# A change to a kernel

A Trainium2 kernel in raw Bass. Each change is traced through the code before it is run; then its result is given, and at the end why.

## The inputs

From the reference program:

~~~python
kernel_name = 'mk_perceiver_d1_seqx_r8_3fe034'
~~~

The reference program's inputs, by name, type and shape:

~~~text
x: float32 [128, 32, 128]
ctx_1024: float32 [128, 257, 128]
mask_BxS_bf1: bool [128, 32]
L0_xattn_attn_norm_w: float32 [2, 128]
L0_xattn_Wq: float32 [2, 128, 1024]
L0_xattn_Wk: float32 [2, 128, 1024]
L0_xattn_Wv: float32 [2, 128, 1024]
L0_xattn_Wo: float32 [2, 1024, 128]
L0_xattn_bo: float32 [2, 128]
L0_xattn_cross_norm_w: float32 [2, 128]
L0_xattn_cWq: float32 [2, 128, 1024]
L0_xattn_cWk: float32 [2, 128, 1024]
L0_xattn_cWv: float32 [2, 128, 1024]
L0_xattn_cWo: float32 [2, 1024, 128]
L0_xattn_cbo: float32 [2, 128]
L0_xattn_ff_norm_w: float32 [2, 128]
L0_xattn_ff_w1: float32 [2, 128, 512]
L0_xattn_ff_b1: float32 [2, 512]
L0_xattn_ff_w2: float32 [2, 512, 128]
L0_xattn_ff_b2: float32 [2, 128]
L0_xattn_norm_out_w: float32 [128]
L0_xattn_proj_w: float32 [128, 128]
L0_xattn_proj_b: float32 [128]
L0_attn_Wq: float32 [128, 128]
L0_attn_Wk: float32 [128, 128]
L0_attn_Wv: float32 [128, 128]
L0_attn_Wo: float32 [128, 128]
L0_ffn_wq: float32 [128, 128]
L0_ffn_bq: float32 [128]
L0_ffn_wk: float32 [128, 128]
L0_ffn_bk: float32 [128]
L0_ffn_wv: float32 [128, 128]
L0_ffn_bv: float32 [128]
L0_ffn_wo: float32 [128, 128]
L0_ffn_bo: float32 [128]
L0_ffn_ln1_g: float32 [128]
L0_ffn_ln1_b: float32 [128]
L0_ffn_ln2_g: float32 [128]
L0_ffn_ln2_b: float32 [128]
L0_ffn_wr: float32 [128, 8]
L0_ffn_w1: float32 [8, 128, 512]
L0_ffn_b1: float32 [8, 512]
L0_ffn_w2: float32 [8, 512, 128]
L0_ffn_b2: float32 [8, 128]
~~~

## The kernel

This version passes the check below. Parts that the changes do not touch are left out, as marked.

~~~python
from contextlib import ExitStack, contextmanager
import numpy as np
import concourse.bass as bass
from concourse import mybir
F32 = mybir.dt.float32
U8 = mybir.dt.uint8
ALU = mybir.AluOpType
ACT = mybir.ActivationFunctionType
AX = mybir.AxisListType
P = 128
B, S, D = 128, 32, 128
BT = P // S
NT = B // BT
LAYERS = 2
NH, DH, ROT = 16, 64, 32
NG = 4
HG = NH // NG
SK = 257
# ... lines 19 to 26 left out
def in_eights(eng, body):
    with eng.Fori(0, NT // 8) as u:
        for j in range(8):
            body(8 * u + j)
def in_pairs(eng, count, tile):
    with eng.Fori(0, count // 2 - 1) as u:
        tile(2 * u, 0, False)
# ... lines 34 to 39 stand in the diff
    def go(self, ins):
        self.n += 1
        ins.then_inc(self.sem, 1)
    def __call__(self, ins):
        self.go(ins)
        self.eng.wait_ge(self.sem, self.base + self.n)
class Core:
    def __init__(self, nc, dram, stack):
        self.nc, self.dram, self.stack = nc, dram, stack
        self.PS = stack.enter_context(nc.psum_tensor("PS", [P, 8, 512], F32))
        self.X = self.buffer(stack, "X", [P, NT, D])
        self.ident = self.buffer(stack, "ident", [P, P])
# ... lines 52 to 54 left out
        self.rstd = self.buffer(stack, "rstd", [P, NT, 1])
        self.x_tiles = dram["x"].rearrange("(t b) s d -> (b s) t d", b=BT)
    def sem(self, name):
        self.sems.append(self.nc.alloc_semaphore(name=name))
# ... lines 59 to 74 left out
        self.core = core
# ... lines 76 to 107 left out
def build(nc, dram):
    with ExitStack() as top:
        core = Core(nc, dram, top)
# ... lines 111 to 122 left out
        HB = core.buffer(top, "HB", [P, NT, D])
# ... lines 124 to 136 left out
def normalise(core, dst, src, name):
    nc, done = core.nc, core.sem(name)
# ... lines 139 to 145 left out
def heads(width, g):
    per = P // width
    first = g % per + 4 * per * (g // per)
    return range(first, first + 4 * per, per)
def perceiver(core, st):
    nc, dram = core.nc, core.dram
    def buf(name, shape, dt=F32):
        return core.buffer(st, name, shape, dt)
# ... lines 154 to 156 left out
    W = {n: buf("w_" + n, [P, NH * ROT]) for n in ("sqR", "skR", "sqN", "skN", "cqR", "ckR")}
# ... lines 158 to 184 left out
    with nc.Fori(0, LAYERS) as l:
        with ExitStack() as tmp:
# ... lines 187 to 200 left out
            with nc.Block() as block:
                @block.sync
                def _(sp):
                    for dst, src in loads:
                        sp.dma_start(dst, src).then_inc(loaded, 16)
# ... lines 206 to 233 left out
class Rope:
    def __init__(self, nc, step, raw, keep, cos, sin, out, swap):
        self.nc, self.step, self.raw, self.keep, self.cos, self.sin, self.out, self.swap = (
            nc, step, raw, keep, cos, sin, out, swap)
    def first(self):
        self.step.go(self.nc.vector.tensor_tensor(self.keep, self.raw, self.cos, ALU.mult))
        self.step(self.nc.vector.stream_shuffle(self.raw, self.raw, self.swap))
    def second(self):
        self.step(self.nc.vector.tensor_tensor(self.raw, self.raw, self.sin, ALU.mult))
        return self.nc.vector.tensor_tensor(self.out, self.raw, self.keep, ALU.add)
# ... lines 244 to 268 stand in the diff
            SCj = SC.rearrange("p (m j) -> p m j", j=S)
            flat = lambda a: a[:].rearrange("p g n -> p (g n)")
            def per_row(v):
                return v[:].unsqueeze(2).to_broadcast([P, NG * BT, S])
            with nc.Block() as block:
                @block.gpsimd
                def _(pool):
                    nc.gpsimd.memset(QD[:], 0.0).then_inc(s["zeroed"], 1)
                    with pool.Fori(0, NT) as n:
                        pool.wait_ge(s["k_turned"], 2 * n + 2)
                        nc.gpsimd.tensor_copy(allow[:, 0, :], mask_bytes[:, n, :]).then_inc(s["pool_steps"], 1)
                        pool.wait_ge(s["pool_steps"], n + 1)
                        pool.sem_inc(s["held"], 1)
                        nc.gpsimd.tensor_scalar(forbid[:], allow[:], -1.0, BIG, ALU.add,
# ... lines 283 to 291 stand in the diff
                            dve.wait_ge(s["rot_ready"], 2 * n + k + 1)
                            if k == 1:
                                dve.wait_ge(s["q_turned"], n + 1)
                            bc = lambda a: tables[a][:, 0:S].unsqueeze(1).to_broadcast([P, NG * BT, S])
                            rope = Rope(nc, step, view(PS[:, k, :]), view(keep[:]), bc(c), bc(i), view(flat(QR)),
                                        SWAP_HALVES)
                            rope.first()
                            if k == 0:
                                rope.second().then_inc(s["q_turned"], 1)
                                continue
                            step(nc.vector.tensor_tensor(rope.raw, rope.raw, rope.sin, ALU.mult))
                            for pair in range(2):
                                r = slice(64 * pair, 64 * pair + 64)
                                nc.vector.tensor_tensor(K[r, :, pair, :],
# ... lines 306 to 347 stand in the diff
                            nc.scalar.activation(K[r, :, pair, :], PS[r, 3, :].rearrange("p (g n) -> p g n", g=NG),
                                                 ACT.Copy).then_inc(s["k_plain_kept"], 1)
                    def rotated(n):
                        act.wait_ge(s["q_turned"], n + 1)
                        for h in range(HG):
# ... lines 353 to 398 stand in the diff
                                        PS[64 * pair:64 * pair + 64, 4, g * P + b * S:g * P + (b + 1) * S],
# ... lines 400 to 429 stand in the diff
        names = ("h_ready", "hT_ready", "hT_kept", "rot_ready", "q_turned", "q_rot_spread", "q_plain_ready",
                 "q_plain_kept", "ctxT_ready", "ctxT_kept", "last_kept", "k_ready", "k_turned", "scores_ready",
                 "top_ready", "exp_done", "inverse_ready", "pT_ready", "pT_kept", "u_ready", "last_part_ready",
                 "u_normed", "uT_ready", "uT_kept", "out_ready", "x_added", "dve_steps", "zeroed", "held")
        self.sems = {n: core.sem("cross_" + n) for n in names}
        self.sems["ctx_loaded"] = [core.sem(f"cross_ctx_loaded{b}") for b in range(BT)]
    def run(self, W, VO, QK, norm_row, bias_row, tables, last_rows_T):
        core, nc, PS, X, s = self.core, self.core.nc, self.core.PS, self.core.X, self.sems
        NS = BT * NG
        NK = 2 * BT
        KEEP_Q, KEEP_K, ADD = 3, 3, 1
        TILE_STEPS = NK * KEEP_K + KEEP_Q + ADD
        ctx = core.dram["ctx"]
        with ExitStack() as st:
            def buf(name, shape):
                return core.buffer(st, "cross_" + name, shape)
            H, HT = buf("H", [P, D]), buf("HT", [P, P])
# ... lines 447 to 454 left out
            PR = [buf(f"PR{i}", [P, SK]) for i in range(4)]
            PT = [buf(f"PT{i}", [P, 2, P]) for i in range(2)]
            last_part = [buf(f"last_part{i}", [P, D]) for i in range(2)]
            U = [buf(f"U{i}", [P, D]) for i in range(2)]
            UT = buf("UT", [P, NH, BT, S])
            minus_top, total, inverse = buf("minus_top", [P, NS]), buf("total", [P, NS]), buf("inverse", [P, NS])
            def pair(src):
                return tables[src][:].unsqueeze(1).to_broadcast([P, 2, SK])
# ... lines 463 to 474 stand in the diff
                    def load(t, b):
                        row = BT * t + b
                        sp.dma_start(C[b][:], ctx[row, 0:2 * P, :].rearrange("(c p) d -> p c d", p=P))\
# ... lines 478 to 482 left out
                    with sp.Fori(0, NT - 1) as t:
                        for b in range(BT):
                            sp.wait_ge(s["u_normed"], t * NS + NG * (b + 1))
                            load(t + 1, b)
                @block.gpsimd
                def _(pool):
# ... lines 489 to 495 left out
                    def tile(n, parity, first, last):
                        for q in range(NS):
                            b, g = divmod(q, NG)
                            if g == 0:
                                pool.wait_ge(s["ctx_loaded"][b], 32 * n + 32)
                            if g == 2 and not (last and b + 2 >= BT):
                                last_column(n, b + 2)
                            pool.wait_ge(s["inverse_ready"], NS * n + q + 1)
                            wait(pool, "u_normed", NS * n + q - 1)
                            pool.sem_inc(s["held"], 1)
                            nc.gpsimd.tensor_scalar(last_part[q % 2][:], last_bc[b][:], PR[q % 4][:, SK - 1:SK],
                                                    inverse[:, q:q + 1], ALU.mult, ALU.mult)\
# ... lines 508 to 514 stand in the diff
                        nc.vector.scalar_tensor_tensor(H[:], X[:, n, :], core.rstd[:, n, :], norm_row[:],
                                                       ALU.mult, ALU.mult).then_inc(s["h_ready"], 1)
                    def key_rope(step, b, half):
                        return Rope(nc, step, PS[:, 0:2, 0:SK], keep[:], pair("cos_k"), pair("sin_k"),
                                    KR[b % 2][:, 2 * half:2 * half + 2, :], SWAP_HALVES)
                    def keys_first(step, n, b, half):
                        dve.wait_ge(s["k_ready"], NK * n + 2 * b + half + 1)
                        wait(dve, "k_turned", NK * n + 2 * b + half)
                        key_rope(step, b, half).first()
                    def keys_second(step, n, b, half):
                        key_rope(step, b, half).second().then_inc(s["k_turned"], 1)
# ... lines 526 to 530 left out
                    def add_out(step, n):
                        dve.wait_ge(s["out_ready"], n + 1)
                        nc.vector.tensor_tensor(X[:, n, :], X[:, n, :], PS[:, 6, 0:D], ALU.add)\
                          .then_inc(s["x_added"], 1)
                        dve.wait_ge(s["x_added"], n + 1)
                        step.go(nc.vector.tensor_tensor(X[:, n, :], X[:, n, :], bias_row[:], ALU.add))
                    def tile(n, parity, first, last):
                        step = Steps(dve, s["dve_steps"], 2 * KEEP_K + KEEP_Q + n * TILE_STEPS - (0 if first else ADD))
                        for q in range(NS + 2 * last):
                            b, g = divmod(q, NG)
                            if q < NS:
# ... lines 542 to 549 stand in the diff
                                nc.vector.reciprocal(inverse[:, r:r + 1], total[:, r:r + 1])\
                                  .then_inc(s["inverse_ready"], 1)
                            if q >= 2 or not first:
                                r = (q - 2) % NS
                                dve.wait_ge(s["u_ready"], NS * n + q - 1)
                                dve.wait_ge(s["last_part_ready"], NS * n + q - 1)
                                dve.wait_ge(s["inverse_ready"], NS * n + q - 1)
                                wait(dve, "uT_ready", NS * n + q - 3)
# ... lines 558 to 563 stand in the diff
                                add_out(step, n - 1)
                            if q == 8 and not last:
                                dve.wait_ge(s["rot_ready"], n + 2)
                                query_rope(step, 6).first()
                            if q == 9 and not last:
                                query_rope(step, 6).second().then_inc(s["q_turned"], 1)
                        assert step.n == TILE_STEPS - ADD * first - (2 * KEEP_K + KEEP_Q) * last
                    step = Steps(dve, s["dve_steps"], 0)
                    hidden(0)
                    keys_first(step, 0, 0, 0)
                    keys_second(step, 0, 0, 0)
                    dve.wait_ge(s["rot_ready"], 1)
                    query_rope(step, 5).first()
# ... lines 577 to 583 stand in the diff
                    def keep_ctxT(n, b):
                        act.wait_ge(s["ctxT_ready"], BT * n + b + 1)
                        nc.scalar.activation(ctxT[:, b % BT, 0:2 * P], PS[:, 6, 0:2 * P],
                                             ACT.Copy).then_inc(s["ctxT_kept"], 1)
                    def keep_hT(n, bank):
                        act.wait_ge(s["hT_ready"], n + 1)
                        nc.scalar.activation(HT[:], PS[:, bank, 0:P], ACT.Copy).then_inc(s["hT_kept"], 1)
# ... lines 591 to 595 left out
                    def spread(n, parity, h):
                        act.wait_ge(s["q_turned"], n + 1)
# ... lines 598 to 600 left out
                    def tile(n, parity, first, last):
                        for q in range(NS + 3 * last):
                            b, g = divmod(q, NG)
                            if q < NS:
                                act.wait_ge(s["top_ready"], NS * n + q + 1)
                                wait(act, "pT_ready", NS * n + q - 3)
                                wait(act, "last_part_ready", NS * n + q - 3)
                                nc.scalar.activation(PR[q % 4][:], PS[:, 2 + q % 2, 0:SK], ACT.Exp,
                                                     bias=minus_top[:, q:q + 1],
                                                     accum_out=total[:, q:q + 1]).then_inc(s["exp_done"], 1)
                            if (1 <= q or not first) and q <= NS:
                                act.wait_ge(s["pT_ready"], NS * n + q)
                                wait(act, "u_ready", NS * n + q - 2)
                                nc.scalar.activation(PT[(q - 1) % 2][:].rearrange("p c n -> p (c n)"),
                                                     PS[:, 4, 0:2 * P], ACT.Copy).then_inc(s["pT_kept"], 1)
                            if q >= 3 or not first:
                                act.wait_ge(s["uT_ready"], NS * n + q - 2)
# ... lines 618 to 631 left out
                    keep_ctxT(0, 0)
                    keep_hT(0, 7)
                    for g in range(NG):
                        keep_plain(0, 0, g, (2, 3, 4, 7)[g])
# ... lines 636 to 642 stand in the diff
                        pe.wait_ge(s["ctx_loaded"][b % BT], 32 * (n + b // BT) + 32)
                        for c in range(2):
                            ins = nc.tensor.transpose(PS[:, 6, c * P:(c + 1) * P], C[b % BT][:, c, :], core.ident[:])
                        ins.then_inc(s["ctxT_ready"], 1)
                    def keys(n, b, half):
                        pe.wait_ge(s["ctxT_kept"], BT * n + b + 1)
                        pe.wait_ge(s["last_kept"], BT * n + b + 1)
                        wait(pe, "k_turned", NK * n + 2 * b + half)
                        for i in range(2):
                            g = 2 * half + i
                            ins = nc.tensor.matmul(PS[:, i, 0:SK], W["ckR"][:, g * P:(g + 1) * P],
                                                   ctxT[:, b % BT, :], start=True, stop=True)
                        ins.then_inc(s["k_ready"], 1)
                    def turn_h(n, bank):
                        pe.wait_ge(s["h_ready"], n + 1)
                        nc.tensor.transpose(PS[:, bank, 0:P], H[:], core.ident[:]).then_inc(s["hT_ready"], 1)
                    def rotary_queries(bank):
# ... lines 660 to 662 left out
                        ins.then_inc(s["rot_ready"], 1)
                    def plain_queries(g, bank):
                        for h in range(HG):
                            ins = nc.tensor.matmul(PS[:, bank, h * P:(h + 1) * P], QK[:, g * HG + h, :], HT[:],
                                                   start=True, stop=True)
                        ins.then_inc(s["q_plain_ready"], 1)
                    def out_tile(n):
                        pe.wait_ge(s["uT_kept"], NS * n + NS)
                        for h in range(NH):
                            ins = nc.tensor.matmul(PS[:, 6, 0:D], UT[:, h].rearrange("p b i -> p (b i)"),
                                                   VO[:, h, :], start=(h == 0), stop=(h == NH - 1))
                        ins.then_inc(s["out_ready"], 1)
                    def bank6(n, q, last):
                        if q == 2:
                            pe.wait_ge(s["q_plain_kept"], NG * n + NG)
                            turn_ctx(n, 2)
                        if q == 3 and not (isinstance(n, int) and n == 0):
                            pe.wait_ge(s["ctxT_kept"], BT * n + 3)
                            out_tile(n - 1)
                        if q == 5 and not last:
                            pe.wait_ge(s["ctxT_kept"], BT * n + 3)
                            wait(pe, "x_added", n)
                            turn_h(n + 1, 6)
                        if q == 6:
                            if last:
                                pe.wait_ge(s["x_added"], n)
                            else:
                                pe.wait_ge(s["hT_kept"], n + 2)
# ... lines 691 to 693 left out
                        if q == 7:
                            pe.wait_ge(s["ctxT_kept"], BT * n + 4)
                            rotary_queries(6)
                        if q == 10:
                            pe.wait_ge(s["q_turned"], n + 2)
# ... lines 699 to 702 left out
                        if q in PLAIN_AT:
                            g = PLAIN_AT.index(q)
                            if g in (0, 3):
                                pe.wait_ge(s["ctxT_kept"], BT * n + (5 if g == 0 else 6))
# ... lines 707 to 709 left out
                    def tile(n, parity, first, last):
                        for q in range(NS + 3 * last):
                            b, g = divmod(q, NG)
                            if q < NS:
# ... lines 714 to 719 left out
                                if g % 2 == 0:
                                    pe.wait_ge(s["k_turned"], NK * n + 2 * b + g // 2 + 1)
                                wait(pe, "exp_done", NS * n + q - 1)
                                out = PS[:, 2 + q % 2, 0:SK]
                                nc.tensor.matmul(out, QN[parity][:, g, b].rearrange("p h i -> p (h i)"),
                                                 ctxT[:, b, :], start=True, stop=False)
# ... lines 726 to 734 stand in the diff
                                for c in range(2):
                                    ins = nc.tensor.transpose(PS[:, 4, c * P:(c + 1) * P],
                                                              PR[(q - 1) % 4][:, c * P:(c + 1) * P], core.ident[:])
                                ins.then_inc(s["pT_ready"], 1)
                            if (2 <= q or not first) and q <= NS + 1:
                                pe.wait_ge(s["pT_kept"], NS * n + q - 1)
                                wait(pe, "u_normed", NS * n + q - 2)
                                for c in range(2):
                                    ins = nc.tensor.matmul(PS[:, 5, 0:D], PT[q % 2][:, c, :],
                                                           C[(q - 2) % NS // NG][:, c, :], start=(c == 0),
                                                           stop=(c == 1))
                                ins.then_inc(s["u_ready"], 1)
                            if q >= 3 or not first:
                                pe.wait_ge(s["u_normed"], NS * n + q - 2)
# ... lines 749 to 754 stand in the diff
                    keys(0, 0, 0)
                    pe.wait_ge(s["hT_kept"], 1)
                    rotary_queries(5)
                    for g in range(NG):
# ... lines 759 to 765 stand in the diff
    def __init__(self, core):
        self.core = core
        names = ("h_ready", "hT_ready", "hT_kept", "hidden_ready", "gelu_done", "out_ready", "added", "done")
        self.sems = {n: core.sem("ffn_" + n) for n in names}
    def run(self, W1, W2, b1, norm_row, bias_row):
        core, nc, PS, s = self.core, self.core.nc, self.core.PS, self.sems
# ... lines 772 to 774 left out
        with ExitStack() as st:
            H = core.buffer(st, "ffn_H", [P, 4, D])
            HT = core.buffer(st, "ffn_HT", [P, 4 * P])
            G = [core.buffer(st, f"ffn_G{i}", [P, FC, 4 * P]) for i in range(2)]
            with nc.Block() as block:
                @block.vector
                def _(dve):
                    def front(n):
                        for j in range(4):
                            nc.vector.scalar_tensor_tensor(H[:, j, :], X4[:, n, j, :], R4[:, n, j, :], norm_row[:],
                                                           ALU.mult, ALU.mult).then_inc(s["h_ready"], 1)
                        dve.wait_ge(s["hT_ready"], n + 1)
                        nc.vector.tensor_copy(HT[:], PS[:, 0, :]).then_inc(s["hT_kept"], 1)
                    def tile(n, parity, last):
                        if not last:
                            front(n + 1)
                        dve.wait_ge(s["out_ready"], n + 1)
                        nc.vector.tensor_tensor(X4[:, n], X4[:, n], PS[:, 5, :].rearrange("p (j d) -> p j d", j=4),
                                                ALU.add).then_inc(s["added"], 1)
                        dve.wait_ge(s["added"], n + 1)
                        nc.vector.tensor_tensor(X4[:, n], X4[:, n], bias_row[:].unsqueeze(1).to_broadcast([P, 4, D]),
                                                ALU.add).then_inc(s["done"], 1)
                    front(0)
                    in_pairs(dve, NU, tile)
                    dve.wait_ge(s["done"], NU)
                @block.scalar
                def _(act):
                    def tile(n, parity, last):
                        for c in range(FC):
                            act.wait_ge(s["hidden_ready"], FC * n + c + 1)
                            nc.scalar.activation(G[parity][:, c, :], PS[:, 1 + c, :], ACT.Gelu,
                                                 bias=b1[:, c:c + 1]).then_inc(s["gelu_done"], 1)
                    in_pairs(act, NU, tile)
                @block.tensor
                def _(pe):
                    def front(n, first):
                        pe.wait_ge(s["h_ready"], 4 * n + 4)
                        for j in range(4):
                            ins = nc.tensor.transpose(PS[:, 0, j * P:(j + 1) * P], H[:, j, :], core.ident[:])
                        ins.then_inc(s["hT_ready"], 1)
                        pe.wait_ge(s["hT_kept"], n + 1)
                        for c in range(FC):
                            if not first:
                                pe.wait_ge(s["gelu_done"], FC * (n - 1) + c + 1)
                            nc.tensor.matmul(PS[:, 1 + c, :], W1[:, c * P:(c + 1) * P], HT[:],
                                             start=True, stop=True).then_inc(s["hidden_ready"], 1)
                    def tile(n, parity, last):
                        if not last:
                            front(n + 1, False)
                        else:
                            pe.wait_ge(s["added"], n)
                        pe.wait_ge(s["gelu_done"], FC * n + FC)
                        for j in range(4):
                            for c in range(FC):
                                ins = nc.tensor.matmul(PS[:, 5, j * D:(j + 1) * D],
                                                       G[parity][:, c, j * P:(j + 1) * P],
                                                       W2[:, c, :], start=(c == 0), stop=(c == FC - 1))
                        ins.then_inc(s["out_ready"], 1)
                    front(0, True)
                    in_pairs(pe, NU, tile)
def project(core, st, HB):
    nc, PS, dram = core.nc, core.PS, core.dram
# ... lines 837 to 841 left out
    loaded, h_ready, hT_ready, hT_kept, out_ready, added, done = (
        core.sem("proj_" + n) for n in ("loaded", "h_ready", "hT_ready", "hT_kept", "out_ready", "added", "done"))
    H = core.buffer(st, "proj_H", [P, 4, D])
    HT = core.buffer(st, "proj_HT", [P, 4 * P])
    Wp = core.buffer(st, "proj_W", [P, D])
    norm_row, bias_row = core.buffer(st, "proj_norm", [P, D]), core.buffer(st, "proj_bias", [P, D])
# ... lines 848 to 887 left out
class SmallAttention:
    def __init__(self, core, st):
        self.core = core
        buf = lambda name, shape: core.buffer(st, "small_" + name, shape)
# ... lines 892 to 896 left out
        self.H, self.HT = buf("H", [P, D]), buf("HT", [P, P])
# ... lines 898 to 900 left out
        self.PR, self.PT = buf("PR", [P, NG, P]), buf("PT", [P, NG, P])
        self.picked, self.OT = buf("picked", [P, BT, HG, S]), buf("OT", [P, BT, S])
    def run(self, X, rotary):
        core, nc, PS, dram = self.core, self.core.nc, self.core.PS, self.core.dram
# ... lines 905 to 909 left out
        W, rows, tables, H, HT = self.W, self.rows, self.tables, self.H, self.HT
# ... lines 911 to 917 left out
        SC = PS[:, 0:4, 0:P].rearrange("p g (b j) -> p g b j", j=S)
        FRONT_STEPS, BACK_STEPS = (7, 5) if rotary else (3, 6)
        def per_row(v):
            return v[:].unsqueeze(3).to_broadcast([P, NG, BT, S])
        def all_tiles(eng, tile):
            with eng.Fori(0, NT - 1) as n:
                tile(n, False)
            tile(NT - 1, True)
        with nc.Block() as block:
# ... lines 927 to 931 left out
            def _(dve):
                def hidden(step, n):
                    norm = nc.vector.tensor_scalar(H[:], X[:, n, :], core.mean_var[:, n, 0:1], core.rstd[:, n, :],
                                                   ALU.subtract, ALU.mult)
                    if rotary:
                        norm.then_inc(h_ready, 1)
                    else:
                        step(norm)
                        step(nc.vector.tensor_tensor(H[:], H[:], rows["g"][:], ALU.mult))
                        nc.vector.tensor_tensor(H[:], H[:], rows["b"][:], ALU.add).then_inc(h_ready, 1)
                def queries_keys(step, n):
                    view = lambda a: a.rearrange("p (b i) -> p b i", i=S)
                    dve.wait_ge(qkv_ready, n + 1)
                    for k, out in enumerate((self.Q, self.K)):
                        raw = PS[:, 6, k * P:(k + 1) * P]
                        if rotary:
# ... lines 948 to 952 left out
                            done = rope.second()
                        else:
                            done = nc.vector.tensor_scalar(out[:], raw, self.cols[:, k:k + 1],
# ... lines 956 to 1003 left out
            def _(act):
                def keep_hT(n):
                    act.wait_ge(hT_ready, n + 1)
                    nc.scalar.activation(HT[:], PS[:, 4, 0:P], ACT.Copy).then_inc(hT_kept, 1)
                def tile(n, last):
                    if not last:
                        keep_hT(n + 1)
                    act.wait_ge(shifted, n + 1)
                    nc.scalar.activation(SC, SC, ACT.Exp).then_inc(exp_done, 1)
                    act.wait_ge(pT_ready, n + 1)
                    nc.scalar.activation(self.PT[:].rearrange("p g n -> p (g n)"), PS[:, 5, :],
                                         ACT.Copy).then_inc(pT_kept, 1)
# ... lines 1016 to 1018 left out
            def _(pe):
                def front(n):
                    pe.wait_ge(h_ready, n + 1)
                    nc.tensor.transpose(PS[:, 4, 0:P], H[:], core.ident[:]).then_inc(hT_ready, 1)
                    pe.wait_ge(hT_kept, n + 1)
                    nc.tensor.matmul(PS[:, 6, 0:P], W["q"][:], HT[:], start=True, stop=True)
                    nc.tensor.matmul(PS[:, 6, P:2 * P], W["k"][:], HT[:], start=True, stop=True)
                    nc.tensor.matmul(PS[:, 6, 2 * P:3 * P], HT[:], W["v"][:], start=True,
                                     stop=True).then_inc(qkv_ready, 1)
# ... lines 1028 to 1059 left out
def experts(core, st, HB):
    nc, PS, dram, X = core.nc, core.PS, core.dram, core.X
    buf = lambda name, shape: core.buffer(st, "moe_" + name, shape)
# ... lines 1063 to 1069 left out
    H, HT = buf("H", [P, 4, D]), buf("HT", [P, 4 * P])
# ... lines 1071 to 1132 left out
    with nc.Block() as block:
# ... lines 1134 to 1145 left out
            nc.vector.tensor_tensor(E[:], L[:], each(row), ALU.subtract).then_inc(S_("shifted"), 1)
# ... lines 1147 to 1192 left out
        def _(pe):
            pe.wait_ge(S_("masks_ready"), 1)
            for k, m in enumerate((M1, M2)):
                flat = m[:].rearrange("p t e -> p (t e)")
# ... lines 1197 to 1346 left out
def kernel(**inputs):
# ... lines 1348 to 1352 left out
    dram = {n: nc.dram_tensor("in_" + n, a.shape, mybir.dt.from_np(a.dtype), kind="ExternalInput").ap()
            for n, a in arrays.items()}
    dram["out"] = nc.dram_tensor("out", (B, S, D), F32, kind="ExternalOutput").ap()
# ... lines 1356 to 1358 left out
~~~

## The check

Each version is built for the chip and then run in the instruction-level simulator with its race detector on. The run must end, and the outputs must be finite and agree with the reference within bounds. A version can fail by a data race, a semaphore race, a deadlock, NaN or inf, wrong values, a read of memory that it has not written, or a refusal by the build. The simulator fills memory that was never written with NaN and refuses most reads of bytes that still belong to an earlier tile. The race detector takes semaphore waits and drains, with what follows from them, as order. Queue order serves between TensorE's matmuls and transposes, except in the row-tile case below; on another engine it does not order a compute instruction's write after an earlier compute instruction's read, whatever the distance. It also counts as data races, when nothing orders them, two engines on one PSUM bank and 32-partition quadrant, reads included; two matmuls from different row tiles of one tiling mode into one bank and quadrant; and two Pool instructions in which different Q7 cores both read or both write the same 16 partitions, the cores being counted from each operand's start partition. A wait on an engine's compute instruction covers its earlier compute instructions. Most reads of SBUF or PSUM bytes last written under another tensor's name are refused, padding included.

## Change 1, to the kernel above

~~~diff
--- before.py
+++ after.py
@@ -34,6 +34,12 @@
         tile(2 * u + 1, 1, False)
     tile(count - 2, 0, False)
     tile(count - 1, 1, True)
+def in_slots(eng, slot):
+    slot(0, 0, True, False)
+    with eng.Fori(0, NT // 2 - 1) as u:
+        slot(2 * u + 1, 1, False, False)
+        slot(2 * u + 2, 0, False, False)
+    slot(NT - 1, 1, False, True)
 class Steps:
     def __init__(self, eng, sem, base):
         self.eng, self.sem, self.base, self.n = eng, sem, base, 0
@@ -244,25 +250,26 @@
 class SelfAttention:
     def __init__(self, core):
         self.core = core
-        names = ("h_ready", "hT_ready", "hT_kept", "rot_ready", "plain_ready", "q_turned", "k_turned",
+        names = ("h_ready", "hv_ready", "x_added", "hT_ready", "hT_kept", "rot_ready", "plain_ready", "q_turned", "k_turned",
                  "q_rot_spread", "q_plain_spread", "k_plain_kept", "mask_ready", "scores_ready", "shifted",
                  "exp_done", "probs_ready", "pT_ready", "pT_kept", "uT_ready", "uT_kept", "out_ready", "dve_steps",
                  "pool_steps", "zeroed", "held")
         self.sems = {n: core.sem("self_" + n) for n in names}
     def run(self, W, VO, norm_row, bias_row, tables, mask_bytes):
         core, nc, PS, X, s = self.core, self.core.nc, self.core.PS, self.core.X, self.sems
-        FRONT_STEPS, BACK_STEPS = 6, 7
+        ROPE, SOFTMAX, ADD = 6, 5, 1
         with ExitStack() as st:
             def buf(name, shape):
                 return core.buffer(st, "self_" + name, shape)
-            H = [buf(f"H{i}", [P, D]) for i in range(2)]
+            H, HV = buf("H", [P, D]), buf("HV", [P, D])
             HT = buf("HT", [P, P])
             keep = buf("keep", [P, NG * P])
             QR = buf("QR", [P, NG, P])
             QD, K = buf("QD", [P, NG, 2, BT, 2, S]), buf("K", [P, NG, 2, P])
             allow, forbid = buf("allow", [P, 1, P]), buf("forbid", [P, 1, P])
             top, total, inverse = buf("top", [P, NG * BT]), buf("total", [P, NG * BT]), buf("inverse", [P, NG * BT])
-            PR, PT = buf("PR", [P, NG, P]), buf("PT", [P, NG, P])
+            PR = [buf(f"PR{i}", [P, NG, P]) for i in range(2)]
+            PT = buf("PT", [P, NG, P])
             UT = buf("UT", [P, NH, BT, S])
             SC = PS[:, 4, :]
             SC3 = SC.rearrange("p (g n) -> p g n", g=NG)
@@ -283,9 +290,9 @@
                                                 ALU.mult).then_inc(s["mask_ready"], 1)
                 @block.vector
                 def _(dve):
-                    def hidden(n, parity):
-                        nc.vector.scalar_tensor_tensor(H[parity][:], X[:, n, :], core.rstd[:, n, :], norm_row[:],
-                                                       ALU.mult, ALU.mult).then_inc(s["h_ready"], 1)
+                    def hidden(n, dst, done):
+                        nc.vector.scalar_tensor_tensor(dst[:], X[:, n, :], core.rstd[:, n, :], norm_row[:],
+                                                       ALU.mult, ALU.mult).then_inc(s[done], 1)
                     def turn(step, n):
                         view = lambda a: a.rearrange("p (m i) -> p m i", i=S)
                         for k, (c, i) in enumerate((("cos_q", "sin_q"), ("cos_k", "sin_k"))):
@@ -306,42 +313,52 @@
                                                         PS[r, 1, :].rearrange("p (g n) -> p g n", g=NG),
                                                         keep[r].rearrange("p (g n) -> p g n", g=NG),
                                                         ALU.add).then_inc(s["k_turned"], 1)
-                    def tile(n, parity, last):
+                    def add_out(step, n):
+                        dve.wait_ge(s["out_ready"], n + 1)
+                        nc.vector.tensor_tensor(X[:, n, :], X[:, n, :], PS[:, 5, 0:D], ALU.add)\
+                          .then_inc(s["x_added"], 1)
+                        dve.wait_ge(s["x_added"], n + 1)
+                        step(nc.vector.tensor_tensor(X[:, n, :], X[:, n, :], bias_row[:], ALU.add))
+                    def slot(m, parity, first, last):
                         if not last:
-                            hidden(n + 1, 1 - parity)
-                        step = Steps(dve, s["dve_steps"], FRONT_STEPS + n * (FRONT_STEPS + BACK_STEPS))
-                        dve.wait_ge(s["scores_ready"], n + 1)
-                        dve.wait_ge(s["mask_ready"], n + 1)
+                            hidden(m + 1, H, "h_ready")
+                        if not first:
+                            hidden(m - 1, HV, "hv_ready")
+                        step = Steps(dve, s["dve_steps"], ROPE + m * (ROPE + SOFTMAX + ADD) - (0 if first else ADD))
+                        dve.wait_ge(s["scores_ready"], m + 1)
+                        dve.wait_ge(s["mask_ready"], m + 1)
                         step(nc.vector.tensor_tensor(SC3, SC3, allow[:].to_broadcast([P, NG, P]), ALU.mult))
                         step(nc.vector.tensor_tensor(SC3, SC3, forbid[:].to_broadcast([P, NG, P]), ALU.add))
                         step(nc.vector.tensor_reduce(top[:], SCj, AX.X, ALU.max))
                         nc.vector.tensor_tensor(SCj, SCj, per_row(top), ALU.subtract).then_inc(s["shifted"], 1)
-                        dve.wait_ge(s["exp_done"], n + 1)
+                        dve.wait_ge(s["exp_done"], m + 1)
                         step(nc.vector.tensor_reduce(total[:], SCj, AX.X, ALU.add))
                         step(nc.vector.reciprocal(inverse[:], total[:]))
-                        nc.vector.tensor_tensor(PR[:].rearrange("p g (b j) -> p (g b) j", j=S), SCj,
+                        nc.vector.tensor_tensor(PR[parity][:].rearrange("p g (b j) -> p (g b) j", j=S), SCj,
                                                 per_row(inverse), ALU.mult).then_inc(s["probs_ready"], 1)
                         if not last:
-                            turn(step, n + 1)
-                        dve.wait_ge(s["out_ready"], n + 1)
-                        step(nc.vector.tensor_tensor(X[:, n, :], X[:, n, :], PS[:, 5, 0:D], ALU.add))
-                        step(nc.vector.tensor_tensor(X[:, n, :], X[:, n, :], bias_row[:], ALU.add))
-                        assert step.n == BACK_STEPS + (0 if last else FRONT_STEPS)
-                    hidden(0, 0)
+                            turn(step, m + 1)
+                        if not first:
+                            add_out(step, m - 1)
+                        assert step.n == SOFTMAX + ROPE * (not last) + ADD * (not first)
+                    hidden(0, H, "h_ready")
                     turn(Steps(dve, s["dve_steps"], 0), 0)
-                    in_pairs(dve, NT, tile)
+                    in_slots(dve, slot)
+                    hidden(NT - 1, HV, "hv_ready")
+                    add_out(Steps(dve, s["dve_steps"], ROPE * NT + SOFTMAX * NT + ADD * (NT - 1)), NT - 1)
                 @block.scalar
                 def _(act):
                     def keep_hT(n):
                         act.wait_ge(s["hT_ready"], n + 1)
                         nc.scalar.activation(HT[:], PS[:, 5, 0:P], ACT.Copy).then_inc(s["hT_kept"], 1)
-                    def plain(n):
+                    def plain_queries(n):
                         act.wait_ge(s["plain_ready"], 2 * n + 1)
                         for x in range(HG):
                             r = slice(32 * x, 32 * x + 32)
                             nc.scalar.activation(QD[r, :, (x // 2 + 1) % 2, :, x % 2, :], PS[r, 2, :].rearrange(
                                 "p (g b i) -> p g b i", g=NG, b=BT), ACT.Copy, scale=DH ** -0.5)\
                               .then_inc(s["q_plain_spread"], 1)
+                    def plain_keys(n):
                         act.wait_ge(s["plain_ready"], 2 * n + 2)
                         for pair in range(2):
                             r = slice(64 * (1 - pair), 64 * (1 - pair) + 64)
@@ -353,46 +370,59 @@
                             r = slice(32 * h, 32 * h + 32)
                             nc.scalar.activation(QD[r, :, h // 2, :, h % 2, :], QR[r].rearrange(
                                 "p g (b i) -> p g b i", b=BT), ACT.Copy).then_inc(s["q_rot_spread"], 1)
-                    def tile(n, parity, last):
-                        if not last:
-                            keep_hT(n + 1)
-                        act.wait_ge(s["shifted"], n + 1)
-                        nc.scalar.activation(SC, SC, ACT.Exp).then_inc(s["exp_done"], 1)
-                        if not last:
-                            plain(n + 1)
+                    def keep_pT(n):
                         act.wait_ge(s["pT_ready"], n + 1)
                         nc.scalar.activation(flat(PT), PS[:, 5, :], ACT.Copy).then_inc(s["pT_kept"], 1)
+                    def keep_uT(n):
                         for b in range(BT):
                             act.wait_ge(s["uT_ready"], BT * n + b + 1)
                             nc.scalar.activation(UT[:, :, b, :], PS[:, 6 + b % 2, :].rearrange("p (h i) -> p h i", i=S),
                                                  ACT.Copy).then_inc(s["uT_kept"], 1)
+                    def slot(m, parity, first, last):
                         if not last:
-                            rotated(n + 1)
+                            keep_hT(m + 1)
+                            plain_queries(m + 1)
+                        act.wait_ge(s["shifted"], m + 1)
+                        nc.scalar.activation(SC, SC, ACT.Exp).then_inc(s["exp_done"], 1)
+                        if not first:
+                            keep_pT(m - 1)
+                        if not last:
+                            plain_keys(m + 1)
+                        if not first:
+                            keep_uT(m - 1)
+                        if not last:
+                            rotated(m + 1)
                     act.wait_ge(s["zeroed"], 1)
                     keep_hT(0)
-                    plain(0)
+                    plain_queries(0)
+                    plain_keys(0)
                     rotated(0)
-                    in_pairs(act, NT, tile)
+                    in_slots(act, slot)
+                    keep_pT(NT - 1)
+                    keep_uT(NT - 1)
                 @block.tensor
                 def _(pe):
-                    def front(n, parity):
+                    def turn_h(n):
                         pe.wait_ge(s["h_ready"], n + 1)
-                        nc.tensor.transpose(PS[:, 5, 0:P], H[parity][:], core.ident[:]).then_inc(s["hT_ready"], 1)
-                        pe.wait_ge(s["hT_kept"], n + 1)
-                        project(2, "sqN", "plain_ready")
-                        project(3, "skN", "plain_ready")
-                        project(0, "sqR", "rot_ready")
+                        nc.tensor.transpose(PS[:, 5, 0:P], H[:], core.ident[:]).then_inc(s["hT_ready"], 1)
                     def project(bank, w, done):
                         for g in range(NG):
                             ins = nc.tensor.matmul(PS[:, bank, g * P:(g + 1) * P], W[w][:, g * P:(g + 1) * P],
                                                    HT[:], start=True, stop=True)
                         ins.then_inc(s[done], 1)
-                    def tile(n, parity, last):
+                    def front(n):
+                        pe.wait_ge(s["hT_kept"], n + 1)
+                        project(2, "sqN", "plain_ready")
+                        project(3, "skN", "plain_ready")
+                        project(0, "sqR", "rot_ready")
+                    def scores(n, last):
                         pe.wait_ge(s["q_plain_spread"], HG * n + HG)
                         pe.wait_ge(s["k_plain_kept"], 2 * n + 2)
                         pe.wait_ge(s["q_rot_spread"], HG * n + HG)
                         pe.wait_ge(s["k_turned"], 2 * n + 2)
                         for g in range(NG):
+                            if g == 2 and not last:
+                                turn_h(n + 1)
                             for pair in range(2):
                                 for b in range(BT):
                                     ins = nc.tensor.matmul(
@@ -400,30 +430,44 @@
                                         QD[:, g, pair, b].rearrange("p h i -> p (h i)"),
                                         K[:, g, pair, b * S:(b + 1) * S], start=True, stop=True)
                         ins.then_inc(s["scores_ready"], 1)
-                        if not last:
-                            front(n + 1, 1 - parity)
+                    def turn_probs(n, parity, last=False):
+                        if last:
+                            pe.wait_ge(s["x_added"], n)
                         pe.wait_ge(s["probs_ready"], n + 1)
                         for g in range(NG):
-                            ins = nc.tensor.transpose(PS[:, 5, g * P:(g + 1) * P], PR[:, g, :], core.ident[:])
+                            ins = nc.tensor.transpose(PS[:, 5, g * P:(g + 1) * P], PR[parity][:, g, :], core.ident[:])
                         ins.then_inc(s["pT_ready"], 1)
-                        if not last:
-                            project(1, "skR", "rot_ready")
+                    def output(n):
+                        pe.wait_ge(s["hv_ready"], n + 1)
                         pe.wait_ge(s["pT_kept"], n + 1)
                         for b in range(BT):
                             if b >= 2:
                                 pe.wait_ge(s["uT_kept"], BT * n + b - 1)
                             r = slice(b * S, (b + 1) * S)
-                            nc.tensor.matmul(PS[:, 6 + b % 2, :], H[parity][r, :], flat(PT)[r],
+                            nc.tensor.matmul(PS[:, 6 + b % 2, :], HV[r, :], flat(PT)[r],
                                              start=True, stop=True).then_inc(s["uT_ready"], 1)
                         pe.wait_ge(s["uT_kept"], BT * n + BT)
                         for h in range(NH):
                             ins = nc.tensor.matmul(PS[:, 5, 0:D], UT[:, h].rearrange("p b i -> p (b i)"), VO[:, h, :],
                                                    start=(h == 0), stop=(h == NH - 1))
                         ins.then_inc(s["out_ready"], 1)
+                    def slot(m, parity, first, last):
+                        scores(m, last)
+                        if not last:
+                            front(m + 1)
+                        if not first:
+                            turn_probs(m - 1, 1 - parity, last)
+                        if not last:
+                            project(1, "skR", "rot_ready")
+                        if not first:
+                            output(m - 1)
                     pe.wait_ge(s["zeroed"], 1)
-                    front(0, 0)
+                    turn_h(0)
+                    front(0)
                     project(1, "skR", "rot_ready")
-                    in_pairs(pe, NT, tile)
+                    in_slots(pe, slot)
+                    turn_probs(NT - 1, (NT - 1) % 2, True)
+                    output(NT - 1)
 class CrossAttention:
     def __init__(self, core):
         self.core = core
@@ -463,12 +507,6 @@
             def wait(eng, name, value):
                 if not (isinstance(value, int) and value <= 0):
                     eng.wait_ge(s[name], value)
-            def all_tiles(eng, tile):
-                tile(0, 0, True, False)
-                with eng.Fori(0, NT // 2 - 1) as u:
-                    tile(2 * u + 1, 1, False, False)
-                    tile(2 * u + 2, 0, False, False)
-                tile(NT - 1, 1, False, True)
             with nc.Block() as block:
                 @block.sync
                 def _(sp):
@@ -508,7 +546,7 @@
                               .then_inc(s["last_part_ready"], 1)
                     last_column(0, 0)
                     last_column(0, 1)
-                    all_tiles(pool, tile)
+                    in_slots(pool, tile)
                 @block.vector
                 def _(dve):
                     def hidden(n):
@@ -542,8 +580,6 @@
                                 dve.wait_ge(s["scores_ready"], NS * n + q + 1)
                                 nc.vector.tensor_reduce(minus_top[:, q:q + 1], PS[:, 2 + q % 2, 0:SK], AX.X, ALU.max,
                                                         negate=True).then_inc(s["top_ready"], 1)
-                                if not (last and b + 1 == BT):
-                                    (keys_first, keys_second)[g % 2](step, n, b + 1, g // 2)
                             if (q >= 1 or not first) and q <= NS:
                                 r = (q - 1) % NS
                                 dve.wait_ge(s["exp_done"], NS * n + q)
@@ -558,6 +594,8 @@
                                 nc.vector.scalar_tensor_tensor(U[q % 2][:], PS[:, 5, 0:D], inverse[:, r:r + 1],
                                                                last_part[q % 2][:], ALU.mult,
                                                                ALU.add).then_inc(s["u_normed"], 1)
+                            if q < NS and not (last and b + 1 == BT):
+                                (keys_first, keys_second)[g % 2](step, n, b + 1, g // 2)
                             if q == 4 and not last:
                                 hidden(n + 1)
                             if q == 4 and not first:
@@ -577,7 +615,7 @@
                     query_rope(step, 5).second().then_inc(s["q_turned"], 1)
                     keys_first(step, 0, 0, 1)
                     keys_second(step, 0, 0, 1)
-                    all_tiles(dve, tile)
+                    in_slots(dve, tile)
                     add_out(step, NT - 1)
                 @block.scalar
                 def _(act):
@@ -636,7 +674,7 @@
                     for h in range(HG):
                         spread(0, 0, h)
                     keep_ctxT(0, 1)
-                    all_tiles(act, tile)
+                    in_slots(act, tile)
                 @block.tensor
                 def _(pe):
                     def turn_ctx(n, b):
@@ -726,9 +764,6 @@
                                 nc.tensor.matmul(out, QRd[parity][:, g, b].rearrange("p h i -> p (h i)"),
                                                  KR[b % 2][:, g, :], start=False, stop=True)\
                                   .then_inc(s["scores_ready"], 1)
-                                if g % 2 == 0 and not (last and b + 1 == BT):
-                                    keys(n, b + 1, g // 2)
-                                bank6(n, q, last)
                             if (1 <= q or not first) and q <= NS:
                                 pe.wait_ge(s["exp_done"], NS * n + q)
                                 wait(pe, "pT_kept", NS * n + q - 1)
@@ -749,6 +784,10 @@
                                 wait(pe, "uT_kept", NS * n + q - 3)
                                 nc.tensor.transpose(PS[:, 7, 0:P], U[(q - 3) % 2][:], core.ident[:])\
                                   .then_inc(s["uT_ready"], 1)
+                            if q < NS:
+                                if g % 2 == 0 and not (last and b + 1 == BT):
+                                    keys(n, b + 1, g // 2)
+                                bank6(n, q, last)
                     pe.wait_ge(s["zeroed"], 2)
                     turn_ctx(0, 0)
                     turn_h(0, 7)
@@ -759,7 +798,7 @@
                         plain_queries(g, (2, 3, 4, 7)[g])
                     turn_ctx(0, 1)
                     keys(0, 0, 1)
-                    all_tiles(pe, tile)
+                    in_slots(pe, tile)
                     pe.wait_ge(s["ctxT_kept"], BT * NT)
                     out_tile(NT - 1)
 class FeedForward:
~~~

### Trace

1. Hunks in order.
 - `in_slots` added: slot 0, a loop over pairs, slot NT-1.
 - Self-attention names: semaphores `hv_ready` and `x_added` are new. `H[2]` becomes `H`, `HV`; `PR` becomes two buffers; step constants are 6, 5, 1.
 - Self DVE: `hidden(n, dst, done)`, `add_out`, and a `slot` that runs the softmax of m and the residual of m-1.
 - Self ACT: `plain` is split, `keep_pT` and `keep_uT` are separate, and `slot` has a new order.
 - Self PE: `turn_h(n+1)` goes inside `scores` at g == 2 (bank 5); `turn_probs` and `output` run one tile behind (banks 5, 6, 7).
 - Cross: `all_tiles` is replaced by `in_slots`. DVE key ropes move behind the U write, and PE `keys` and `bank6` move to the end of each q (banks 0, 1, 6).

2. Trips of `in_slots`, NT = 32: slot 0 parity 0; u = 0..14 gives 1..30 with odd parity 1; slot 31 parity 1. `turn_probs(m - 1, 1 - parity)` reads PR[0] in slot 1 and PR[1] in slot 2, and the tail `(NT - 1) % 2` is 1. These match the writer's `PR[parity]`. The cross `tile(n, parity, first, last)` functions take the same arguments as before, and the removed loop had the same trips.

3. `dve_steps` count. A `turn` makes 3 + 3 = 6, the softmax 3 + 2 = 5, `add_out` 1 (its first add goes to `x_added`). Slot 0 starts at 6 and makes 11, ending at 17. Slot 1 starts at 6 + 12 - 1 = 17. Slot 31 starts at 6 + 372 - 1 = 377, makes 6, ends at 383. The tail base is 192 + 160 + 31 = 383. The asserts hold.

4. Can H or HV be overwritten while PE reads it? `hidden(m + 1, H)` follows `turn(m)` on DVE, which waited `rot_ready`; that projection waited `hT_kept` m+1, after `turn_h(m)`. HV for m-1 is written after `add_out(m - 2)` waited `out_ready` m-1, which PE raises after all reads of HV in `output(m - 2)`. PE reads the new one after `hv_ready` n+1.

5. X[m-1] is read by `hidden(m - 1, HV)` and later overwritten on the same DVE queue, which alone would not order the write. `add_out` waits `out_ready` m, and `output(m - 1)` waited `hv_ready` m, so the read is complete through PE. The bias add waits `x_added` n+1 for its own input. Both are ordered by waits.

6. Bank 5, the most shared one, in slot m.
 - `turn_h(m+1)` writes while DVE might still read the output of m-2. It waits `h_ready` m+2, raised by `hidden(m+1)` after `add_out(m-2)` on DVE; the wait covers the earlier instruction.
 - `turn_probs(m-1)` overwrites the hidden transpose. `front(m+1)` already waited `hT_kept` m+2.
 - `output` waits `pT_kept` before writing the same bank.
 - In slot 31 there is no `turn_h`; `pe.wait_ge(s["x_added"], n)` with n = 30 covers `add_out(29)`. The tail uses n = 31, covering `add_out(30)`.
 - Slot 0's `turn_h(1)` follows `front(0)`'s wait on `hT_kept` 1.
 No two engines meet there.

7. The other self banks. `project(2)` and `project(3)` for m+1 come after `scores(m)` waited `q_plain_spread` 4m+4 and `k_plain_kept` 2m+2; banks 0 and 1 are released by `k_turned` 2m+2. Bank 4 for m+1 is written after `k_turned` 2m+4, which DVE raises after reading the probabilities of m. In `output`, row tiles b and b+2 share bank 6 or 7; the skill page on PSUM names that collision. The `uT_kept` wait BT*n+b-1 stands between them, and BT*n+BT closes the tile.

8. ACT now does `plain_queries(m+1)` before waiting `shifted`. Does it overwrite QD under `scores(m)`? It waits `plain_ready` 2m+3, raised by `project(2)` after every score matmul of m. The Trainium skill's tensor page has matmuls complete in program order, so QD is free. HT is rewritten after `hT_ready` m+2, which lies behind `project(1, "skR")` of the preceding slot. `plain_keys` comes behind exp, so K is also free. PT and UT are rewritten after `pT_ready` or `uT_ready` of a later PE instruction than their readers. PR[parity] of m-2 was read before `out_ready` m-1.

9. Deadlock in self slots. PE's mid-score wait `h_ready` m+2 is met at the top of DVE slot m, before DVE waits `scores_ready`. DVE's `turn(m+1)` needs `rot_ready` 2m+4; PE reaches it after `turn_probs(m-1)`, needing only the previous slot's probabilities. PE `output` needs `pT_kept` m, ACT after exp(m), then `keep_uT`; ACT places `rotated(m+1)` after those. DVE's q_turned wait is on its own earlier write. The graph runs forward. Slot 0 skips all back parts alike on the three engines.

10. Cross PE order at q is now scores(q), probability transpose(q-1), u(q-2), uT(q-3), then keys and bank6. Before keys it needs `exp_done` for q-1, `pT_kept` for q-2, `u_normed` for q-3, and `uT_kept` for q-4. DVE and ACT give these in their iteration q-1. DVE at the end of q waits `k_ready` from that end of PE's q. Sample q = 8: `keys(n, 3, 0)` needs bank6's ctxT from q = 6; DVE then runs `keys_first`, and `keys_second` at q = 9; scores at q = 12 wait for it. No cycle. ACT's tile lines 618 to 631 are left out. Any wait they hold on PE's iteration q is still met, since PE needs nothing from the end of ACT's iteration q in its front part.

11. Did the moved-over instructions lose order? Bank 4 transposes at q = 1 follow `exp_done` 1, behind ACT's `keep_plain`. Bank 5 at q = 2 follows exp, hence DVE's start-up query rope through `top_ready`. Bank 7 at q = 3 follows `u_normed`. KR[(b+1)%2] is rewritten after `scores_ready` of tile b. `keep` is guarded by `k_turned`, and its order with the query rope at q = 8 and 9 is unchanged. For last, q >= 16 skips both by `q < NS`.

12. Bank6 relations: out_tile at q = 3 feeds `add_out` at DVE q = 4; `hidden` at 4 feeds `turn_h` at 5; rotary at 7 feeds `query_rope` at 8; `q_turned` at 9 meets the wait at 10. Each consumer still stands after its producer.

13. Space and legality: one more PR buffer is 2 KiB per partition in a scoped stack; two more semaphores; both totals are not printed. Operands keep their kinds.

14. Every changed access closed. The riskiest is `turn_h(m+1)` into bank 5 amid the scores, closed by `pe.wait_ge(s["h_ready"], n + 1)` behind the previous `add_out`. The forecast is a pass, with left-out ACT lines and the semaphore total as the remaining doubt.

Verdict before the run: it passes the check (chance of passing: 87 in 100).

### Result

The version failed with a data race.

~~~text
RaceCondition: Single-core race (core 0)
WRITE(cross_UT) without proper synchronization with prior op READ(cross_UT) which is PE instruction #2597, but this WRITE is only synchronized with PE instructions through #2596.
Prior Instruction I-4720 :  PE Matmult wait:S[cross_uT_kept]>=R[PE_tmp_4717] out=[dt.float32@PS_set+3072:[[4096, 128], [1, 128]]] in=[dt.float32@VO_c_set:[[2048, 128], [1, 128]], dt.float32@cross_UT_set:[[2048, 128], [1, 128]]] start_tensor_calc=True stop_tensor_calc=False tile_size=(128, 128) tile_position=(0, 0) 
Current Instruction I-3694 : ACT Activation wait:S[cross_uT_ready]>=R[Activation_tmp_3639] out=[dt.float32@cross_UT_set:[[2048, 128], [128, 4], [1, 32]]] in=[dt.float32@PS_set+3584:[[4096, 128], [1, 128]], 0, 1, 0] func=ActivationFunctionType.Copy  update:S[cross_uT_kept]++1
~~~

## Trying a fix

The message says that ACT's copy into `cross_UT`, released by `cross_uT_ready`, is ordered only through PE #2596, while PE #2597, a matmul with `cross_uT_kept` and `VO_c`, reads `UT`. That matmul opens `out_tile(n - 1)`. At q == 3 PE raises count NS*n + 1 by its bank 7 transpose, exactly the count on which ACT overwrites the first part of `UT`. Moving `bank6(n, q, last)` behind that transpose put the reader after the release; before the change it stood in front. A repair must put all of `out_tile(n - 1)` before the q == 3 transpose. Its need, `uT_kept` NS*n, is already that transpose's own wait. Moving only this call keeps the new late place of `keys` and the other bank 6 work. No other printed moved call reads `UT`.

~~~diff
--- before.py
+++ after.py
@@ -715,7 +715,4 @@
                             pe.wait_ge(s["q_plain_kept"], NG * n + NG)
                             turn_ctx(n, 2)
-                        if q == 3 and not (isinstance(n, int) and n == 0):
-                            pe.wait_ge(s["ctxT_kept"], BT * n + 3)
-                            out_tile(n - 1)
                         if q == 5 and not last:
                             pe.wait_ge(s["ctxT_kept"], BT * n + 3)
@@ -783,4 +780,7 @@
                                 pe.wait_ge(s["u_normed"], NS * n + q - 2)
                                 wait(pe, "uT_kept", NS * n + q - 3)
+                                if q == 3 and not first:
+                                    pe.wait_ge(s["ctxT_kept"], BT * n + 3)
+                                    out_tile(n - 1)
                                 nc.tensor.transpose(PS[:, 7, 0:P], U[(q - 3) % 2][:], core.ident[:])\
                                   .then_inc(s["uT_ready"], 1)
~~~

The `uT_ready` count that frees `UT` now comes from a PE instruction behind all sixteen readers, so ACT's wait covers them. Bank 6 keeps its `ctxT_kept` wait, and `add_out` still finds `out_ready` before its q == 4. No count or buffer changes. A deadlock would need ACT to keep that context only after PE's q == 3 transpose, which the passing version's earlier wait makes unlikely. A second hidden race in left-out lines remains the main doubt. Chance of passing: 88 in 100.

The patched version passed the check.

The run confirms that the cross-attention order passes the check; the patched version was not run on a chip. The patch cures the fault: ACT's `uT_ready` wait at q == 3 now covers every read in `out_tile(n - 1)`. It gives up only that call's new place behind the transpose. The try's "must" was too strong: an ACT wait for `out_ready` at n before that copy would order the same pair. The deadlock it called unlikely is ruled out without the left-out ACT lines: the passing kernel already had the `ctxT_kept` wait in front of the q == 3 transpose, and the change left ACT's tile as it was.

## Why change 1 failed

The deciding rule is the check's: a wait on an engine's compute instruction covers its earlier compute instructions, and none issued later. In the passing kernel `bank6(n, q, last)` stood in front of the q == 3 transpose, so `out_tile(n - 1)` was covered. The Trainium skill's TensorE page adds that matmuls start and complete in program order.

A chip could be harmed too: the engines run independently, so ACT can replace tile n - 1's columns before `out_tile` reads them. No run shown here prints a wrong output.

The trace in hindsight. Step 12 fell short, though the pairs it lists hold: "out_tile at q = 3 feeds `add_out` at DVE q = 4 ... Each consumer still stands after its producer." It followed only what `out_tile` produces, never the `UT` it reads. Step 11 asked whether moved instructions lost order, but visited banks 4, 5, 7, `KR` and `keep`, not cross `UT`; step 8's `UT` is the self-attention buffer.

Step 10 set down the new order, with uT(q-3) before bank6, and used it only to look for a cycle. Setting that order beside ACT's `act.wait_ge(s["uT_ready"], NS * n + q - 2)` would have shown the lost cover. Step 14's "Every changed access closed" is therefore false. The self-attention counts in steps 2 and 3 hold.

To carry over. When an engine's instructions are moved behind one that increments a semaphore, list the buffers the moved instructions read or write, and check whether another engine's overwrite of what they read, or its read or write of what they write, relied on that increment to cover them.
